# A change to a kernel

A Trainium2 kernel in raw Bass. Each change is traced through the code before it is run; then its result is given, and at the end why.

## The inputs

From the reference program:

~~~python
kernel_name = 'mk_seq_postln_d1_jaxref_r4_2bd950'
~~~

The reference program's inputs, by name, type and shape:

~~~text
L0_attn_x: float32 [2, 2048, 256]
L0_attn_time_decay: float32 [256]
L0_attn_time_first: float32 [256]
L0_attn_time_mix_k: float32 [1, 1, 256]
L0_attn_time_mix_v: float32 [1, 1, 256]
L0_attn_time_mix_r: float32 [1, 1, 256]
L0_attn_Wk: float32 [256, 256]
L0_attn_Wv: float32 [256, 256]
L0_attn_Wr: float32 [256, 256]
L0_attn_Wo: float32 [256, 256]
L0_ffn_W1: float32 [8, 256, 1024]
L0_ffn_b1: float32 [8, 1024]
L0_ffn_W2: float32 [8, 1024, 256]
L0_ffn_b2: float32 [8, 256]
L0_ffn_Wg: float32 [256, 8]
L0_ffn_bg: float32 [8]
~~~

## The kernel

This version passes the check below. Parts that the changes do not touch are left out, as marked.

~~~python
from contextlib import ExitStack, nullcontext
import numpy as np
import concourse.bass as bass
from concourse import mybir
ALU = mybir.AluOpType
ACT = mybir.ActivationFunctionType
AX = mybir.AxisListType
F32 = mybir.dt.float32
F32R = mybir.dt.float32r
I32 = mybir.dt.int32
U32 = mybir.dt.uint32
P = 128
class Step:
# ... lines 14 to 20 left out
    def fixed(self):
        return self.m is None
    @property
    def number(self):
# ... lines 25 to 38 left out
    def upto(self, each, n=None):
        n = each if n is None else n
        if self.fixed:
            return self.off * each + n
        return self.m * (self.every * each) + (self.off * each + n)
def build(nc, x, decay, first, mix_k, mix_v, mix_r, wkT, wvT, wrT, woT, w1, b1, w2, b2, wgT, bg, out):
    B, T, C = x.shape
    E, _, F = w1.shape
    CC = C // P
    TC = 256
    NCH = T // TC
    TH = TC // P
    J = B * TH
    N = B * TC
    W = CC * N
    TOKENS = B * T
    BLK = 256
# ... lines 56 to 59 left out
    DUMMY = E * REGION
    REC = C + 1
    NOWHERE = 1 << 20
    FC = F // P
    PIECES = T // P
    RING = 4
# ... lines 66 to 71 stand in the diff
    x1d = nc.dram_tensor("x1_dram", (B, T, C), F32, kind="Internal").ap()
    with ExitStack() as ctx:
        def sb(name, shape, dt=F32, where=ctx):
            return where.enter_context(nc.sbuf_tensor(name, shape, dt))
        def sem(name):
            return ctx.enter_context(nc.semaphore(name))
        ident = sb("ident", [P, P])
        before = sb("before", [P, P])
# ... lines 80 to 82 left out
        decay_c = consts_c[:, 3 * CC:4 * CC]
        first_c = consts_c[:, 4 * CC:5 * CC]
# ... lines 85 to 89 left out
        dest_all = sb("dest_all", [P, NCH * J * 2], I32)
        half_neg = sb("half_neg", [P, J])
        eps_b = sb("eps_b", [P, J])
        top2 = sb("top2", [P, NCH, J, 2])
        score = sb("score", [P, NCH * J, 2])
        score_t = sb("score_t", [P, NCH * J, 2])
        pad_rec = sb("pad_rec", [P, REC])
# ... lines 97 to 100 left out
        ends_f = sb("ends_f", [1, E])
        starts_f = sb("starts_f", [1, E])
        rowbase = sb("rowbase", [1, E])
        pad_row = sb("pad_row", [1, E], I32)
        ends = sb("ends", [1, E], I32)
        RECS = J * 2 * REC
        staging = sb("staging", [P, max(WE, 2 * RECS)])
        raw = staging[:, 0:WE]
        rec = [staging[:, n * RECS:(n + 1) * RECS].rearrange("p (j k c) -> p j k c", j=J, k=2) for n in range(2)]
        block_f = sb("block_f", [1, BLOCKS, E])
        past_s = sb("past_s", [1, BLOCKS, E])
        past_e = sb("past_e", [1, BLOCKS, E])
        block_row = sb("block_row", [1, BLOCKS])
        row_f = sb("row_f", [1, BLOCKS])
        ex_f = sb("ex_f", [1, BLOCKS])
# ... lines 116 to 124 left out
        shift = sb("shift", [P, 2, J])
        neg_mean = sb("neg_mean", [P, J])
        stats = sb("stats", [P, J, 6])
        mv = sb("mv", [P, J, 2])
        phase_a = ExitStack()
        sb("w_slot0_place", [P, 2 * WE], F32, phase_a)
        xin = [sb(f"xin{n}", [P, B, TH, C], F32, phase_a) for n in range(2)]
        xres = [sb(f"xres{n}", [P, B, TH, C], F32, phase_a) for n in range(2)]
        xh = [sb(f"xh{n}", [P, CC, B, TC + 2], F32R, phase_a) for n in range(2)]
        xl = [sb(f"xl{n}", [P, CC, B, TC + 2], F32R, phase_a) for n in range(2)]
        wq = sb("wq", [P, 3, 2, 2, CC, C], F32R, phase_a)
        wo = sb("wo", [P, CC, C], F32, phase_a)
        wg = sb("wg", [P, CC, E], F32, phase_a)
        w_row = sb("w_row", [P, CC, TC], F32, phase_a)
# ... lines 139 to 159 stand in the diff
        x1T = sb("x1T", [P, CC, N], F32, phase_a)
        m8 = sb("m8", [P, J, 8], F32, phase_a)
# ... lines 162 to 173 left out
        xT_ps = ps("xT_ps", [P, CC, N], phase_a)
        k_ps = ps("k_ps", [P, CC, N], phase_a)
        vr_ps = [ps(f"vr_ps{n}", [P, N], phase_a) for n in range(2)]
# ... lines 177 to 182 left out
        wx = sb("wx", [P, 2, 2, WE], F32R)
# ... lines 184 to 206 left out
        carried = sem("carried")
        bias1_done, top2_done = sem("bias1_done"), sem("top2_done")
        consts_in, gate_in, raw_in = sem("consts_in"), sem("gate_in"), sem("raw_in")
        weights_in = [sem(f"weights_in{n}") for n in range(3)]
        consts_turned = sem("consts_turned")
        made, made2, padded = sem("made"), sem("made2"), sem("padded")
        setup_act, setup_dve = sem("setup_act"), sem("setup_dve")
        scaled = [sem(f"scaled{n}") for n in range(3)]
        w_hi, w_lo = sem("w_hi"), sem("w_lo")
        xin_in = [sem(f"xin_in{n}") for n in range(2)]
# ... lines 217 to 226 stand in the diff
        dest_done, cnt_done = sem("dest_done"), sem("cnt_done")
        x1T_done, x1T_out, lg_done = sem("x1T_done"), sem("x1T_out"), sem("lg_done")
        route, rank_done, slots = sem("route"), sem("rank_done"), sem("slots")
        rec_out = [sem(f"rec_out{n}") for n in range(2)]
        x1_out = [sem(f"x1_out{n}") for n in range(2)]
        table, table_done, pads_out = sem("table"), sem("table_done"), sem("pads_out")
        bias_in, hi_done, weights_ready = sem("bias_in"), sem("hi_done"), sem("weights_ready")
        bias1_in, bias1_turned = sem("bias1_in"), sem("bias1_turned")
        rec_in = [sem(f"rec_in{n}") for n in range(RING)]
        y_out = [sem(f"y_out{n}") for n in range(RING)]
        tx_done, txh_done, txl_done = sem("tx_done"), sem("txh_done"), sem("txl_done")
        mm1_done, act_done = sem("mm1_done"), sem("act_done")
        aTh_done, aTl_done = sem("aTh_done"), sem("aTl_done")
        mm2_done, y_done = [sem(f"mm2_done{n}") for n in range(BH)], sem("y_done")
        exp_done, score_done = sem("exp_done"), sem("score_done")
        yy_in = [sem(f"yy_in{n}") for n in range(RING)]
        res_out = [sem(f"res_out{n}") for n in range(RING)]
        xx_in, y2_done, c_sum2 = sem("xx_in"), sem("y2_done"), sem("c_sum2")
        c_sum, c_bn, c_mv, c_var, c_rstd, c_res = (sem(n) for n in ("c_sum", "c_bn", "c_mv", "c_var", "c_rstd", "c_res"))
# ... lines 246 to 248 left out
        def chunks(eng, body):
            plain = lambda n: Step(None, n, 2, NCH)
            for n in range(-2, 2):
                body(plain(n))
            with eng.Fori(1, NCH // 2 - 1) as m:
                body(Step(m, 0, 2, NCH))
                body(Step(m, 1, 2, NCH))
            for n in range(NCH - 2, NCH + 2):
# ... lines 257 to 277 left out
        def column(i, b, k):
            at = (i.off // TH * J + b * TH + i.off % TH) * 2 + k
            return at if i.fixed else i.m * (i.every // TH * J * 2) + at
        def after(eng, semaphore, value):
            if not isinstance(value, int) or value > 0:
                eng.wait_ge(semaphore, value)
        def take_wait(eng):
            eng.sem_inc(carried, 1)
        def load_chunk(sp, to, ap, i, done):
            for b in range(B):
                sp.dma_start(to[:, b], ap[b, bass.ds(i.number * TC, TC), :].rearrange("(h p) c -> p h c", p=P)).then_inc(done, 16)
        def store_chunk(sp, ap, i, rows, done):
            for b in range(B):
                sp.dma_start(ap[b, bass.ds(i.number * TC, TC), :].rearrange("(h p) c -> p h c", p=P), rows[:, b]).then_inc(done, 16)
        def phase_b_may_start(eng):
            eng.wait_ge(table_done, 1)
            for n in range(2):
                eng.wait_ge(rec_out[n], NCH // 2 * REC_DMAS + BG)
                eng.wait_ge(x1_out[n], NCH // 2 * B * 16 + BG)
        def wscaled_of(n):
            return wscaled[n][:].rearrange("p c b t -> p (c b t)").rearrange("p (a c d) -> p a c d", a=2, c=CC)
        def scale_matrix(eng, n):
            eng.wait_ge(weights_in[n], 16)
            src = wraw[n][:].rearrange("p c b t -> p (c b t)")
            for a, factor in ((0, unmix_c), (1, mix_c)):
                for cc in range(CC):
                    eng.tensor_scalar(wscaled_of(n)[:, a, cc, :], src[:, cc * C:(cc + 1) * C], factor[:, n, cc:cc + 1], 0.0,
                                      ALU.mult, ALU.add).then_inc(scaled[n], 1)
        block = ctx.enter_context(nc.Block())
# ... lines 307 to 322 stand in the diff
            sp.dma_start(wo[:], woT.rearrange("(c p) d -> p c d", p=P)).then_inc(gate_in, 16)
            sp.dma_start(wg[:], wgT.rearrange("(c p) e -> p c e", p=P)).then_inc(gate_in, 16)
            def load_raw(e):
                sp.dma_start(raw[:, 0:W1E].rearrange("p (c f) -> p c f", c=CC),
                             w1[e].rearrange("(c p) f -> p c f", p=P)).then_inc(raw_in, 16)
                sp.dma_start(raw[:, W1E:WE].rearrange("p (c d) -> p c d", c=FC),
# ... lines 329 to 333 left out
            def step(i):
# ... lines 335 to 338 left out
                if (i - 2).exists:
                    sp.wait_ge(x1_done, (i - 2).upto(J))
# ... lines 341 to 343 left out
                if c.exists:
                    store_chunk(sp, x1d, c, rec[c.slot][:, :, 0, 0:C].rearrange("p (b h) c -> p b h c", b=B), x1_out[c.slot])
            chunks(sp, step)
            sp.wait_ge(table, 2)
            for e in range(E):
                row = sp.value_load(pad_row[0:1, e:e + 1], min_val=0, max_val=DUMMY - BLK)
                sp.dma_start(xs[bass.ds(row, BLK), :].rearrange("(h p) c -> p h c", p=P),
                             pad_rec[:].unsqueeze(1).broadcast_to([P, BH, REC])).then_inc(pads_out, 16)
            phase_b_may_start(sp)
            sp.wait_ge(weights_ready, 1)
            sp.wait_ge(rec_in[0], 16)
            load_raw(1)
            sp.dma_start(b2_b[:], b2.rearrange("(a e) c -> a (e c)", a=1).broadcast_to([P, E * C])).then_inc(bias_in, 16)
            for e in range(2, E):
                sp.wait_ge(weights_ready, e)
# ... lines 359 to 369 left out
            def load_outputs(i):
                sp.dma_start(yy[i.slot][:], ys_t[:, bass.ds(i.number * P, P), :].rearrange("b p c -> p b c")).then_inc(yy_in[i.slot], 16)
            def store_results(i):
                sp.wait_ge(c_res, i.upto(B))
                sp.dma_start(out[:, bass.ds(i.number * P, P), :].rearrange("b p c -> p b c"), res[i.slot][:]).then_inc(res_out[i.slot], 16)
# ... lines 375 to 392 left out
        def _(pool):
            pool.memset(ident[:], 0.0).then_inc(made, 1)
# ... lines 395 to 399 left out
            pool.affine_select(out=ident[:], in_=ident[:], compare_op=ALU.not_equal, fill=1.0, base=0,
# ... lines 401 to 407 left out
            for i in range(NCH):
                pool.iota(dest_all[:, i * 2 * J:(i + 1) * 2 * J], [[2 * T, B], [2 * P, TH], [1, 2]],
                          base=2 * TC * i, channel_multiplier=2).then_inc(made2, 1)
            pool.memset(xh[0][:, :, :, 0:1].bitcast(F32), 0.0).then_inc(xh_done, 1)
            pool.memset(xl[0][:, :, :, 0:1].bitcast(F32), 0.0).then_inc(xl_done, 1)
            pool.memset(pad_rec[:, 0:C], 0.0).then_inc(padded, 1)
            pool.memset(pad_rec[:, C:REC].bitcast(I32), NOWHERE).then_inc(padded, 1)
            def split(e):
                pool.wait_ge(raw_in, 32 * (e + 1))
                pool.tensor_scalar(wx[:, e % 2, 0, :], raw, 1.0, 0.0, ALU.mult, ALU.add).then_inc(hi_done, 1)
                pool.wait_ge(hi_done, e + 1)
                pool.tensor_tensor(wx[:, e % 2, 1, :], raw, wx[:, e % 2, 0, :].bitcast(F32),
                                   ALU.subtract).then_inc(weights_ready, 1)
            pool.wait_ge(setup_dve, 2)
            scale_matrix(pool, 1)
            scale_matrix(pool, 2)
            pool.iota(block_f[:], [[1, BLOCKS], [0, E]], base=0, channel_multiplier=0,
                      allow_small_or_imprecise_dtypes=True).then_inc(made, 1)
            pool.iota(block_row[:], [[BLK, BLOCKS]], base=-DUMMY, channel_multiplier=0,
                      allow_small_or_imprecise_dtypes=True).then_inc(made, 1)
            pool.wait_ge(padded, 2)
            for n in range(2):
                pool.dma_start(xs[DUMMY + 64 * n:DUMMY + 64 * n + 64, :], pad_rec[64 * n:64 * n + 64, :]).then_inc(rec_out[n], 16)
            pool.wait_ge(raw_in, 32)
            pool.tensor_scalar(wx[:, 0, 0, :], raw, 1.0, 0.0, ALU.mult, ALU.add).then_inc(hi_done, 1)
# ... lines 433 to 452 stand in the diff
                    pool.tensor_tensor(var_e[:], mv[:, :, 1], eps_b[:], ALU.add).then_inc(vare_done, 1)
                    pool.tensor_scalar(neg_mean[:], mv[:, :, 0], -1.0, 0.0, ALU.mult, ALU.add).then_inc(vare_done, 1)
# ... lines 455 to 457 left out
                    pool.tensor_tensor(shift[:, c.slot, :], neg_mean[:], rstd[:, c.slot, :], ALU.mult).then_inc(rstd_done, 1)
                c = i - 2
                if c.exists:
# ... lines 461 to 464 left out
                    for j in range(J):
                        for k in range(2):
                            n = 2 * j + k
                            pool.indirect_dma_start(
                                xs, bass.IndirectOffsetOnAxis(ap=slot_i[c.slot][:, n:n + 1], axis=0),
                                rec[c.slot][:, j, k, :], None, bounds_check=DUMMY - 1,
# ... lines 471 to 492 left out
            def norm_step(i):
# ... lines 494 to 497 left out
                pool.tensor_tensor(var_e[:, 0:B], mv_c[n][:, :, 1], eps_b[:, 0:B], ALU.add).then_inc(c_var, 1)
# ... lines 499 to 502 left out
                pool.tensor_tensor(shift_c[n][:], neg_mean[:, 0:B], rstd_c[n][:], ALU.mult).then_inc(c_rstd, 1)
            pieces(pool, norm_step)
        @block.tensor
        def _(pe):
            pe.wait_ge(made2, 7 + NCH)
            pe.wait_ge(consts_in, 5 * 16)
            pe.transpose(small_ps[:, 256:256 + 5 * CC], const_rows[:], ident[0:5 * CC, 0:5 * CC]).then_inc(consts_turned, 1)
            def turn_biases():
                pe.wait_ge(bias1_in, 16)
                pe.wait_ge(setup_dve, 1)
                pe.transpose(small_ps[:, 256:256 + E * FC], b1_rows[:], ident[0:E * FC, 0:E * FC]).then_inc(bias1_turned, 1)
            def transpose_x(c):
# ... lines 515 to 518 left out
                for cc in range(CC):
                    for j in range(J):
                        ins = pe.transpose(xT_ps[:, cc, j * P:(j + 1) * P],
                                           xin[c.slot][:, j // TH, j % TH, cc * P:(cc + 1) * P], ident[:])
                    ins.then_inc(xT_done, 1)
            def project(c, mat, oc, out_ps):
                terms = [(cc, now, a, b) for cc in range(CC) for now in range(2)
                         for a, b in ((0, xh), (0, xl), (1, xh))]
                for n, (cc, now, part, xpart) in enumerate(terms):
                    ins = pe.matmul(out_ps.rearrange("p (b t) -> p b t", b=B), wq[:, mat, now, part, cc, oc * P:(oc + 1) * P],
                                    xpart[c.slot][:, cc, :, now:now + TC],
                                    start=n == 0, stop=n == len(terms) - 1)
                return ins
            def out_project(c, b):
                for h in range(TH):
                    for cc in range(CC):
                        ins = pe.matmul(wo_ps[:, h, :], mixed[:, cc, b, h * P:(h + 1) * P], wo[:, cc, :],
                                        start=cc == 0, stop=cc == CC - 1)
                ins.then_inc(wo_done, 1)
            def score_rows(c):
                if c.exists:
                    pe.wait_ge(x1T_out, c.upto(CC))
                    pe.wait_ge(dest_done, c.upto(1))
                    pe.matmul(lg_ps, ones[0:1, :], bg_b[0:1, :].unsqueeze(1).broadcast_to([1, J, E]), start=True, stop=False)
                    for j in range(J):
                        for cc in range(CC):
                            ins = pe.matmul(lg_ps[:, j, :], x1T[:, cc, j * P:(j + 1) * P], wg[:, cc, :],
# ... lines 546 to 575 stand in the diff
                        if (i + 2).exists:
                            transpose_x(i + 2)
                    c = i - 1
                    if c.exists:
                        if n == 0:
                            if c.fixed and c.number == 0:
                                pe.wait_ge(gate_in, 48)
                            after(pe, res_done, (c - 1).upto(2))
                        else:
                            pe.wait_ge(res_done, c.upto(2, 1))
                        pe.wait_ge(mixed_done, c.upto(B, n + 1))
                        out_project(c, n)
                if i.fixed and i.number == -2:
                    turn_biases()
                if i.fixed and i.number >= NCH:
                    score_rows(i - 2)
                c = i - 2
                if c.exists:
                    pe.wait_ge(route, c.upto(ROUTE1))
                    pe.matmul(rank_ps, before[:], picks[:], start=True, stop=False)
                    for j in range(J - 1):
                        pe.matmul(rank_ps[:, j + 1:J, :], ones[:], picks[:, j:j + 1, :].broadcast_to([P, J - 1 - j, E]),
                                  start=False, stop=False)
                    pe.matmul(rank_ps, ones[:], seen[:].unsqueeze(1).broadcast_to([P, J, E]), start=False, stop=True).then_inc(rank_done, 1)
# ... lines 600 to 612 stand in the diff
                for b in range(FC // 2):
                    after(pe, act_done, (t - 1).upto(FC, 2 * b + 2))
                    for f in range(2):
                        terms = [(cc, part, a) for cc in range(CC) for part, a in ((0, xTh), (0, xTl), (1, xTh))]
                        for k, (cc, part, xpart) in enumerate(terms):
                            off = cc * F + (2 * b + f) * P
                            ins = pe.matmul(hT_ps[b][:, f, :], wx[:, s, part, off:off + P], xpart[t.slot % 2][:, cc, :],
                                            start=k == 0, stop=k == len(terms) - 1)
                    ins.then_inc(mm1_done, 1)
            def product2(t, s, h):
                terms = [(fc, a, b) for fc in range(FC) for a, b in ((aTh, 0), (aTh, 1), (aTl, 0))]
                for k, (fc, apart, part) in enumerate(terms):
                    off = W1E + fc * C
                    ins = pe.matmul(y_ps[h], apart[t.slot % 2][:, fc, h * P:(h + 1) * P], wx[:, s, part, off:off + C],
                                    start=k == 0, stop=k == len(terms) - 1)
                ins.then_inc(mm2_done[h], 1)
            used = blocks_in_use(pe)
            def block_step(t):
                u = t + 2
                if u.exists:
                    with if_used(pe, used, u):
                        pe.wait_ge(rec_in[u.slot], u.turn(16, 16))
                        after(pe, txl_done, (u - 1).upto(1))
                        for cc in range(CC):
                            for h in range(BH):
                                ins = pe.transpose(xT2_ps[:, cc, h * P:(h + 1) * P], recs[u.slot][:, h, cc * P:(cc + 1) * P], ident[:])
                        ins.then_inc(tx_done, 1)
                u = t + 1
                if u.exists:
                    with if_used(pe, used, u):
# ... lines 643 to 645 left out
                        pe.wait_ge(weights_ready, expert + 1)
# ... lines 647 to 650 left out
                if t.exists:
                    with if_used(pe, used, t):
# ... lines 653 to 659 left out
                        if t.fixed and t.number == 0:
# ... lines 661 to 664 left out
                        else:
                            full = pe.value_load(full_t[0:1, bass.ds(t.number, 1)], min_val=0, max_val=1)
# ... lines 667 to 675 left out
        def _(act):
            act.wait_ge(setup_dve, 1)
            act.activation(decay_c, decay_c, ACT.Exp).then_inc(setup_act, 1)
            def upper_weights(n):
                act.wait_ge(scaled[n], 2 * CC)
                act.activation(wq[:, n, :, 0, :, :], wscaled_of(n), ACT.Copy).then_inc(w_hi, 1)
            upper_weights(0)
# ... lines 683 to 718 stand in the diff
                    after(act, k_done, (c - 2).upto(CC))
                    if not c.fixed or c.number > 0:
# ... lines 721 to 723 left out
                    for cc in range(CC):
                        act.activation(xh[c.slot][:, cc, :, 1:TC + 1], xT_ps[:, cc, :].rearrange("p (b t) -> p b t", b=B),
                                       ACT.Copy).then_inc(xh_done, 1)
                c = i - 2
                if c.exists:
                    act.wait_ge(x1_done, c.upto(J))
# ... lines 730 to 736 stand in the diff
                                       ACT.Sigmoid).then_inc(gate_out, 1)
                if i.exists:
                    act.wait_ge(den_done, i.upto(1))
                    after(act, mixed_done, (i - 1).upto(B))
                    act.activation(r0[:], den[:], ACT.Ln).then_inc(ln_done, 1)
                    act.wait_ge(ln_done, i.upto(1))
                    act.activation(r0[:], r0[:], ACT.Exp, scale=-1.0).then_inc(r0_done, 1)
                c = i - 1
                if c.exists:
# ... lines 746 to 748 left out
                    for j in range(J):
                        act.activation(rec[c.slot][:, j, 0, 0:C], xres[c.slot][:, j // TH, j % TH, :], ACT.Identity,
                                       bias=shift[:, c.slot, j:j + 1], scale=rstd[:, c.slot, j:j + 1]).then_inc(x1_done, 1)
# ... lines 752 to 754 left out
                if i.fixed and i.number == -2:
# ... lines 756 to 760 left out
            def load_records(u):
                row = act.value_load(row_t[0:1, bass.ds(u.number, 1)], min_val=0, max_val=DUMMY)
                act.dma_start(recs[u.slot][:], xs[bass.ds(row, BLK), :].rearrange("(h p) c -> p h c", p=P)).then_inc(rec_in[u.slot], 16)
            load_records(Step(None, 0, RING, BLOCKS))
            act.wait_ge(score_done, 1)
            act.activation(score_t[:, :, 0:1], score_t[:, :, 0:1], ACT.Exp).then_inc(exp_done, 1)
            def activate(u, expert, func):
                for b in range(FC // 2 + 1):
                    if b < FC // 2:
                        act.wait_ge(mm1_done, u.upto(FC // 2, b + 1))
                        after(act, aTl_done, (u - 1).upto(FC // 2, b + 1))
                        for f in range(2):
                            act.activation(act_T[:, 2 * b + f, :], hT_ps[b][:, f, :], func,
                                           bias=b1_c[:, bass.ds(expert * FC + (2 * b + f), 1)]).then_inc(act_done, 1)
# ... lines 775 to 795 left out
            def second_outputs(i):
# ... lines 797 to 799 left out
                for b in range(B):
                    act.activation(y2[i.slot][:, b, :], yy[i.slot][:, b, C:2 * C], ACT.Copy,
                                   scale=flat[:, bass.ds(column(i, b, 1), 1)]).then_inc(y2_done, 1)
# ... lines 803 to 806 left out
            def normalise(i):
# ... lines 808 to 810 left out
                for b in range(B):
                    act.activation(res[i.slot][:, b, :], zz[i.slot][:, b, :], ACT.Identity,
                                   bias=shift_c[i.slot][:, b:b + 1], scale=rstd_c[i.slot][:, b:b + 1]).then_inc(c_res, 1)
# ... lines 814 to 817 left out
        def _(dve):
            dve.wait_ge(consts_turned, 1)
            dve.tensor_copy(consts_c[:], small_ps[:, 256:256 + 5 * CC]).then_inc(setup_dve, 1)
            dve.wait_ge(setup_dve, 1)
            dve.tensor_scalar(unmix_c[:], mix_c, -1.0, 1.0, ALU.mult, ALU.add).then_inc(setup_dve, 1)
            dve.wait_ge(setup_dve, 2)
            scale_matrix(dve, 0)
            def lower_weights(n):
                dve.wait_ge(w_hi, n + 1)
                dve.tensor_tensor(wq[:, n, :, 1, :, :], wscaled_of(n), wq[:, n, :, 0, :, :].bitcast(F32), ALU.subtract).then_inc(w_lo, 1)
            lower_weights(0)
            def finish_setup():
                lower_weights(1)
                lower_weights(2)
# ... lines 832 to 841 stand in the diff
            def stabilise(i):
                if i.fixed and i.number == 0:
                    dve.memset(o_all[:, :, :, 0:1], LOWEST).then_inc(o_carry, 1)
                else:
                    dve.wait_ge(o_done, (i - 1).upto(CC * B))
                    dve.tensor_copy(o_all[:, :, :, 0:1], o_all[:, :, :, TC:TC + 1]).then_inc(o_carry, 1)
                dve.wait_ge(o_carry, i.upto(1))
                dve.wait_ge(k_done, i.upto(CC))
                for cc in range(CC):
                    for b in range(B):
                        dve.tensor_tensor_scan(o_all[:, cc, b, 1:TC + 1], w_row[:, cc, :],
# ... lines 853 to 881 stand in the diff
                take_wait(dve)
                for j in range(J):
# ... lines 884 to 888 left out
                dve.tensor_copy(top2[:].rearrange("p i j k -> p (i j k)")[:, bass.ds(c.number * (2 * J), 2 * J)].rearrange(
# ... lines 890 to 893 left out
                dve.tensor_tensor(hot[:], expert_no[:].unsqueeze(1).unsqueeze(1).broadcast_to([P, J, 2, E]),
                                  idxf[:].unsqueeze(3).broadcast_to([P, J, 2, E]), ALU.is_equal).then_inc(route, 1)
# ... lines 896 to 918 stand in the diff
                if not c.fixed or c.number > 0:
                    dve.wait_ge(xl_done, (c - 1).upto(CC + 1))
                    dve.tensor_copy(xl[c.slot][:, :, :, 0:1],
                                    xl[1 - c.slot][:, :, :, TC:TC + 1].bitcast(F32)).then_inc(xl_done, 1)
                for cc in range(CC):
# ... lines 924 to 935 stand in the diff
                    dve.bn_stats(stats[:, j, :], xres[c.slot][:, j // TH, j % TH, :]).then_inc(bn_done, 1)
                dve.wait_ge(bn_done, c.upto(J))
# ... lines 938 to 940 left out
            def place(c):
                dve.wait_ge(rank_done, c.upto(1))
                dve.tensor_tensor(rank[:], rank_ps, region_no[:].unsqueeze(1).broadcast_to([P, J, E]), ALU.add).then_inc(slots, 1)
                dve.tensor_reduce(newly[:], picks[:].rearrange("p j e -> p e j"), AX.X, ALU.add).then_inc(slots, 1)
                dve.wait_ge(slots, c.upto(ROUTE2, 2))
                dve.tensor_tensor(spread[:], hot[:], rank[:].unsqueeze(2).broadcast_to([P, J, 2, E]), ALU.mult).then_inc(slots, 1)
                dve.wait_ge(slots, c.upto(ROUTE2, 3))
                dve.tensor_tensor(seen[:], seen[:], newly[:], ALU.add).then_inc(slots, 1)
                dve.wait_ge(slots, c.upto(ROUTE2, 4))
                dve.tensor_reduce(slot_f[:], spread[:], AX.X, ALU.add).then_inc(slots, 1)
                dve.wait_ge(slots, c.upto(ROUTE2, 5))
                dve.tensor_copy(slot_i[c.slot][:].rearrange("p (j k) -> p j k", j=J), slot_f[:]).then_inc(slots, 1)
            def label(c):
                dve.wait_ge(rec_out[c.slot], c.turn(REC_DMAS, BG))
                dve.tensor_copy(rec[c.slot][:, :, :, C:REC].bitcast(I32),
                                dest_all[:, bass.ds(c.number * (2 * J), 2 * J)].rearrange("p (j k a) -> p j k a", j=J, a=1)
# ... lines 957 to 961 left out
            def add_residual(c, b):
# ... lines 963 to 965 left out
                dve.tensor_tensor(xres[c.slot][:, b], wo_ps[:], xres[c.slot][:, b], ALU.add).then_inc(res_done, 1)
# ... lines 967 to 1090 left out
            last = Step(None, PIECES - 1, RING, PIECES)
# ... lines 1092 to 1111 left out
~~~

## The check

Each version is built for the chip and then run in the instruction-level simulator with its race detector on. The run must end, and the outputs must be finite and agree with the reference within bounds. A version can fail by a data race, a semaphore race, a deadlock, NaN or inf, wrong values, a read of memory that it has not written, or a refusal by the build. The simulator fills memory that was never written with NaN and refuses most reads of bytes that still belong to an earlier tile. The race detector takes semaphore waits and drains, with what follows from them, as order. Queue order serves between TensorE's matmuls and transposes, except in the row-tile case below; on another engine it does not order a compute instruction's write after an earlier compute instruction's read, whatever the distance. It also counts as data races, when nothing orders them, two engines on one PSUM bank and 32-partition quadrant, reads included; two matmuls from different row tiles of one tiling mode into one bank and quadrant; and two Pool instructions in which different Q7 cores both read or both write the same 16 partitions, the cores being counted from each operand's start partition. A wait on an engine's compute instruction covers its earlier compute instructions. Most reads of SBUF or PSUM bytes last written under another tensor's name are refused, padding included.

## Change 1, to the kernel above

~~~diff
--- before.py
+++ after.py
@@ -66,6 +66,7 @@
     W1E, W2E = CC * F, FC * C
     WE = W1E + W2E
     LOWEST = -1e38
+    CAP = float(2 ** 60)
     EPS = 1e-5
     xs = nc.dram_tensor("records_dram", (DUMMY + BLK, REC), F32, kind="Internal").ap()
     ys = nc.dram_tensor("expert_out_dram", (2 * TOKENS, C), F32, kind="Internal").ap()
@@ -139,21 +140,20 @@
         o_all = sb("o_all", [P, CC, B, TC + 1], F32, phase_a)
         p_all = sb("p_all", [P, CC, B, TC + 1], F32, phase_a)
         q_all = sb("q_all", [P, CC, B, TC + 1], F32, phase_a)
-        s_buf = sb("s_buf", [P, CC, B, TC], F32, phase_a)
-        A1 = sb("A1", [P, CC, B, TC], F32, phase_a)
-        B1 = sb("B1", [P, CC, B, TC], F32, phase_a)
-        A2 = sb("A2", [P, CC, B, TC], F32, phase_a)
-        B2 = sb("B2", [P, CC, B, TC], F32, phase_a)
+        nd = sb("nd", [P, CC, B, TC], F32, phase_a)
+        bonus = sb("bonus", [P, CC, B, TC], F32, phase_a)
+        A2 = sb("A2", [P, CC, B, TC + 1], F32, phase_a)
+        B2 = sb("B2", [P, CC, B, TC + 1], F32, phase_a)
         v = [sb(f"v{n}", [P, CC, B, TC], F32, phase_a) for n in range(2)]
         gate = [sb(f"gate{n}", [P, CC, B, TC], F32, phase_a) for n in range(2)]
-        b2v = sb("b2v", [P, CC, B, TC], F32, phase_a)
-        bv = sb("bv", [P, CC, B, TC], F32, phase_a)
+        b2v = sb("b2v", [P, CC, B, TC + 1], F32, phase_a)
+        ev = sb("ev", [P, CC, B, TC], F32, phase_a)
         num = sb("num", [P, CC, B, TC], F32, phase_a)
         den = sb("den", [P, CC, B, TC], F32, phase_a)
         r0 = sb("r0", [P, CC, B, TC], F32, phase_a)
         newton = sb("newton", [P, CC, B, TC], F32, phase_a)
         mixed = newton
-        wraw = [s_buf, A1, B1]
+        wraw = [nd, bonus, ev]
         wscaled = [num, den, r0]
         const_rows = sb("const_rows", [5 * CC, P], F32, phase_a)
         b1_rows = sb("b1_rows", [E * FC, P], F32, phase_a)
@@ -217,10 +217,10 @@
         xres_in = [sem(f"xres_in{n}") for n in range(2)]
         xT_done, xh_done, xl_done = sem("xT_done"), sem("xh_done"), sem("xl_done")
         vr_done, k_done, v_out, gate_out = sem("vr_done"), sem("k_done"), sem("v_out"), sem("gate_out")
-        o_carry, o_done, s_done, d3_done, d2_done = (sem(n) for n in ("o_carry", "o_done", "s_done", "d3_done", "d2_done"))
-        relu_done, a1_done, b1_done, a2_done, b2_done = (sem(n) for n in ("relu_done", "a1_done", "b1_done", "a2_done", "b2_done"))
+        o_carry, o_done, nd_done, nd_opening = (sem(n) for n in ("o_carry", "o_done", "nd_done", "nd_opening"))
+        relu_done, a2_done, b2_done, bonus_done = (sem(n) for n in ("relu_done", "a2_done", "b2_done", "bonus_done"))
         qp_carry, q_done, p_done = sem("qp_carry"), sem("q_done"), sem("p_done")
-        b2v_done, bv_done, aq_done, den_done, num_done = (sem(n) for n in ("b2v_done", "bv_done", "aq_done", "den_done", "num_done"))
+        b2v_done, ev_done, den_done, num_done, gated_done = (sem(n) for n in ("b2v_done", "ev_done", "den_done", "num_done", "gated_done"))
         ln_done, r0_done, div_done, mixed_done = sem("ln_done"), sem("r0_done"), sem("div_done"), sem("mixed_done")
         wo_done, res_done, bn_done, mv_done = sem("wo_done"), sem("res_done"), sem("bn_done"), sem("mv_done")
         vare_done, rstd_done, x1_done, rec2_done = sem("vare_done"), sem("rstd_done"), sem("x1_done"), sem("rec2_done")
@@ -307,16 +307,16 @@
         @block.sync
         def _(sp):
             plain = lambda n: Step(None, n, 2, NCH)
-            for n, row in enumerate([m.rearrange("a b (c p) -> (a b c) p", p=P) for m in (mix_v, mix_r, mix_k)] +
+            for n, row in enumerate([m.rearrange("a b (c p) -> (a b c) p", p=P) for m in (mix_k, mix_v, mix_r)] +
                                     [v.rearrange("(c p) -> c p", p=P) for v in (decay, first)]):
                 sp.dma_start(const_rows[n * CC:(n + 1) * CC, :], row).then_inc(consts_in, 16)
             def load_matrix(n, w):
                 sp.dma_start(wraw[n][:].rearrange("p c b t -> p (c b t)")[:, 0:CC * C].rearrange("p (c d) -> p c d", c=CC),
                              w.rearrange("(c p) d -> p c d", p=P)).then_inc(weights_in[n], 16)
-            load_matrix(0, wvT)
+            load_matrix(0, wkT)
             load_chunk(sp, xin[0], x, plain(0), xin_in[0])
-            load_matrix(1, wrT)
-            load_matrix(2, wkT)
+            load_matrix(1, wvT)
+            load_matrix(2, wrT)
             sp.dma_start(bg_b[:], bg.rearrange("(a e) -> a e", a=1).broadcast_to([P, E])).then_inc(gate_in, 16)
             sp.dma_start(b1_rows[:], b1.rearrange("e (c p) -> (e c) p", p=P)).then_inc(bias1_in, 16)
             load_chunk(sp, xin[1], x, plain(1), xin_in[1])
@@ -433,20 +433,6 @@
             pool.wait_ge(hi_done, 1)
             pool.tensor_tensor(wx[:, 0, 1, :], raw, wx[:, 0, 0, :].bitcast(F32), ALU.subtract).then_inc(weights_ready, 1)
             def step(i):
-                if i.exists:
-                    pool.wait_ge(b2_done, i.upto(1))
-                    pool.wait_ge(v_out, i.upto(CC))
-                    after(pool, p_done, (i - 1).upto(CC * B))
-                    pool.tensor_tensor(b2v[:], B2[:], v[i.slot][:], ALU.mult).then_inc(b2v_done, 1)
-                    pool.wait_ge(b1_done, i.upto(1))
-                    after(pool, num_done, (i - 1).upto(2))
-                    pool.tensor_tensor(bv[:], B1[:], v[i.slot][:], ALU.mult).then_inc(bv_done, 1)
-                    pool.wait_ge(a1_done, i.upto(1))
-                    pool.wait_ge(q_done, i.upto(CC * B))
-                    after(pool, mixed_done, (i - 1).upto(B))
-                    pool.tensor_tensor(den[:], A1[:], q_all[:, :, :, 0:TC], ALU.mult).then_inc(aq_done, 1)
-                    pool.wait_ge(aq_done, i.upto(1))
-                    pool.tensor_tensor(den[:], den[:], B1[:], ALU.add).then_inc(den_done, 1)
                 c = i - 1
                 if c.exists:
                     pool.wait_ge(mv_done, c.upto(J))
@@ -546,30 +532,34 @@
                                             start=False, stop=j == J - 1 and cc == CC - 1)
                     ins.then_inc(lg_done, 1)
             def step(i):
-                for n in range(CC):
-                    c = i + 1
-                    if c.exists:
-                        if n == 0:
-                            if c.fixed and c.number == 0:
-                                pe.wait_ge(w_lo, 1)
-                            pe.wait_ge(xl_done, c.upto(CC + 1))
+                c = i + 1
+                if c.exists:
+                    if c.fixed and c.number == 0:
+                        pe.wait_ge(w_lo, 1)
+                    pe.wait_ge(xl_done, c.upto(CC + 1))
+                    after(pe, nd_done, i.upto(CC))
+                    for oc in range(CC):
+                        project(c, 0, oc, k_ps[:, oc, :]).then_inc(k_done, 1)
+                    if c.fixed and c.number == 0:
+                        pe.wait_ge(w_lo, 2)
+                    for n in range(CC):
                         after(pe, gate_out, i.upto(CC, n + 1))
-                        project(c, 0, n, vr_ps[n][:]).then_inc(vr_done, 1)
-                    c = i - 2
-                    if c.exists and n == CC - 1:
-                        pe.wait_ge(x1_done, c.upto(J))
-                        for cc in range(CC):
-                            for j in range(J):
-                                ins = pe.transpose(xT_ps[:, cc, j * P:(j + 1) * P],
-                                                   rec[c.slot][:, j, 0, cc * P:(cc + 1) * P], ident[:])
-                            ins.then_inc(x1T_done, 1)
+                        project(c, 1, n, vr_ps[n][:]).then_inc(vr_done, 1)
+                c = i - 2
+                if c.exists:
+                    pe.wait_ge(x1_done, c.upto(J))
+                    for cc in range(CC):
+                        for j in range(J):
+                            ins = pe.transpose(xT_ps[:, cc, j * P:(j + 1) * P],
+                                               rec[c.slot][:, j, 0, cc * P:(cc + 1) * P], ident[:])
+                        ins.then_inc(x1T_done, 1)
                 for n in range(CC):
                     c = i + 1
                     if c.exists:
                         if c.fixed and c.number == 0:
-                            pe.wait_ge(w_lo, 2)
+                            pe.wait_ge(w_lo, 3)
                         pe.wait_ge(v_out, c.upto(CC, n + 1))
-                        project(c, 1, n, vr_ps[n][:]).then_inc(vr_done, 1)
+                        project(c, 2, n, vr_ps[n][:]).then_inc(vr_done, 1)
                     if n == 0:
                         if not i.fixed or i.number < NCH:
                             score_rows(i - 2)
@@ -600,13 +590,6 @@
                     if c.fixed and c.number == NCH - 1:
                         pe.wait_ge(slots, c.upto(ROUTE2, 4))
                         pe.matmul(cnt_ps, ones[:], seen[:], start=True, stop=True).then_inc(cnt_done, 1)
-                c = i + 1
-                if c.exists:
-                    if c.fixed and c.number == 0:
-                        pe.wait_ge(w_lo, 3)
-                    after(pe, d2_done, i.upto(1))
-                    for oc in range(CC):
-                        project(c, 2, oc, k_ps[:, oc, :]).then_inc(k_done, 1)
             chunks(pe, step)
             phase_b_may_start(pe)
             def product1(t, s):
@@ -683,36 +666,30 @@
             def copy_v(c, cc):
                 act.wait_ge(vr_done, c.upto(2 * CC, cc + 1))
                 if cc == 0:
-                    after(act, bv_done, (c - 2).upto(1))
+                    after(act, ev_done, (c - 2).upto(1))
                 act.activation(v[c.slot][:, cc], vr_ps[cc][:].rearrange("p (b t) -> p b t", b=B), ACT.Copy).then_inc(v_out, 1)
             def step(i):
+                if i.exists:
+                    act.wait_ge(nd_done, i.upto(CC))
+                    after(act, p_done, (i - 1).upto(1))
+                    act.activation(A2[:, :, :, 1:TC + 1], nd[:], ACT.Relu, scale=-1.0).then_inc(relu_done, 1)
+                    act.activation(B2[:, :, :, 1:TC + 1], nd[:], ACT.Relu).then_inc(relu_done, 1)
+                    act.wait_ge(relu_done, i.upto(2, 1))
+                    act.activation(A2[:, :, :, 1:TC + 1], A2[:, :, :, 1:TC + 1], ACT.Exp, scale=-1.0).then_inc(a2_done, 1)
+                    act.wait_ge(relu_done, i.upto(2))
+                    act.activation(B2[:, :, :, 1:TC + 1], B2[:, :, :, 1:TC + 1], ACT.Exp, scale=-1.0).then_inc(b2_done, 1)
+                    after(act, ev_done, (i - 1).upto(1))
+                    for cc in range(CC):
+                        act.activation(bonus[:, cc], nd[:, cc], ACT.Exp, scale=-1.0, bias=first_c[:, cc:cc + 1]).then_inc(bonus_done, 1)
                 c = i + 1
                 if c.exists:
-                    copy_v(c, 0)
-                if i.exists:
-                    act.wait_ge(s_done, i.upto(CC))
-                    after(act, num_done, (i - 1).upto(2, 1))
-                    after(act, den_done, (i - 1).upto(1))
-                    act.activation(A1[:], s_buf[:], ACT.Relu).then_inc(relu_done, 1)
-                    act.activation(B1[:], s_buf[:], ACT.Relu, scale=-1.0).then_inc(relu_done, 1)
+                    for cc in range(CC):
+                        copy_v(c, cc)
                 c = i - 2
                 if c.exists:
                     for cc in range(CC):
                         act.wait_ge(x1T_done, c.upto(CC, cc + 1))
                         act.activation(x1T[:, cc, :], xT_ps[:, cc, :], ACT.Copy).then_inc(x1T_out, 1)
-                if i.exists:
-                    act.wait_ge(d3_done, i.upto(1))
-                    for cc in range(CC):
-                        act.activation(A2[:, cc], A2[:, cc], ACT.Exp, bias=decay_c[:, cc:cc + 1]).then_inc(a2_done, 1)
-                    act.wait_ge(d2_done, i.upto(1))
-                    act.activation(B2[:], B2[:], ACT.Exp).then_inc(b2_done, 1)
-                c = i + 1
-                if c.exists:
-                    copy_v(c, 1)
-                if i.exists:
-                    act.wait_ge(relu_done, i.upto(2))
-                    act.activation(B1[:], B1[:], ACT.Exp, scale=-1.0).then_inc(b1_done, 1)
-                    act.activation(A1[:], A1[:], ACT.Exp, scale=-1.0).then_inc(a1_done, 1)
                 c = i + 2
                 if c.exists:
                     act.wait_ge(xT_done, c.upto(CC))
@@ -730,7 +707,7 @@
                     act.activation(rec[c.slot][:, :, 1, 0:C], rec[c.slot][:, :, 0, 0:C], ACT.Copy).then_inc(rec2_done, 1)
                 c = i + 1
                 if c.exists:
-                    after(act, mixed_done, (c - 2).upto(B))
+                    after(act, gated_done, (c - 2).upto(1))
                     for cc in range(CC):
                         act.wait_ge(vr_done, c.upto(2 * CC, CC + cc + 1))
                         act.activation(gate[c.slot][:, cc], vr_ps[cc][:].rearrange("p (b t) -> p b t", b=B),
@@ -832,10 +809,12 @@
                 dve.wait_ge(setup_act, 1)
                 dve.tensor_scalar(decay_c, decay_c, -1.0, None, ALU.mult).then_inc(setup_dve, 1)
                 dve.wait_ge(setup_dve, 3)
+                dve.tensor_tensor(first_c, first_c, decay_c, ALU.add).then_inc(setup_dve, 1)
+                dve.memset(A2[:, :, :, 0:1], 0.0).then_inc(setup_dve, 1)
                 for cc in range(CC):
                     dve.tensor_copy(w_row[:, cc, :], decay_c[:, cc:cc + 1].broadcast_to([P, TC])).then_inc(setup_dve, 1)
                 dve.memset(seen[:], 0.0).then_inc(setup_dve, 1)
-                dve.wait_ge(setup_dve, 4 + CC)
+                dve.wait_ge(setup_dve, 6 + CC)
                 dve.wait_ge(made2, 7 + NCH)
                 dve.wait_ge(bias1_turned, 1)
                 dve.tensor_copy(b1_c[:], small_ps[:, 256:256 + E * FC]).then_inc(bias1_done, 1)
@@ -853,29 +832,28 @@
                                                k_ps[:, cc, b * TC:(b + 1) * TC], o_all[:, cc, b, 0:1],
                                                ALU.add, ALU.max).then_inc(o_done, 1)
                 dve.wait_ge(o_done, i.upto(CC * B))
-                after(dve, relu_done, (i - 1).upto(2))
+                after(dve, bonus_done, (i - 1).upto(CC))
+                opening = i.fixed and i.number == 0
                 for cc in range(CC):
-                    dve.scalar_tensor_tensor(out=s_buf[:, cc], in0=k_ps[:, cc, :].rearrange("p (b t) -> p b t", b=B),
-                                             scalar=first_c[:, cc:cc + 1], in1=o_all[:, cc, :, 0:TC],
-                                             op0=ALU.add, op1=ALU.subtract).then_inc(s_done, 1)
-                dve.tensor_tensor(A2[:], o_all[:, :, :, 0:TC], o_all[:, :, :, 1:TC + 1], ALU.subtract).then_inc(d3_done, 1)
-                after(dve, b2v_done, (i - 1).upto(1))
-                dve.tensor_tensor(B2[:], k_ps[:].rearrange("p c (b t) -> p c b t", b=B), o_all[:, :, :, 1:TC + 1],
-                                  ALU.subtract).then_inc(d2_done, 1)
+                    dve.scalar_tensor_tensor(out=nd[:, cc], in0=o_all[:, cc, :, 0:TC], scalar=decay_c[:, cc:cc + 1],
+                                             in1=k_ps[:, cc, :].rearrange("p (b t) -> p b t", b=B),
+                                             op0=ALU.add, op1=ALU.subtract).then_inc(nd_opening if opening else nd_done, 1)
+                if opening:
+                    dve.wait_ge(nd_opening, CC)
+                    for cc in range(CC):
+                        dve.tensor_scalar(nd[:, cc, :, 0:1].rearrange("p b t -> p (b t)"), first_c[:, cc:cc + 1].broadcast_to([P, B]),
+                                          0.0, None, ALU.min).then_inc(nd_done, 1)
             def divide(c):
                 dve.wait_ge(r0_done, c.upto(1))
                 after(dve, wo_done, (c - 1).upto(2))
                 dve.tensor_tensor(newton[:], den[:], r0[:], ALU.mult).then_inc(div_done, 1)
-                dve.wait_ge(div_done, c.upto(3, 1))
+                dve.wait_ge(div_done, c.upto(2, 1))
                 dve.scalar_tensor_tensor(out=newton[:], in0=newton[:], scalar=2.0, in1=r0[:],
                                          op0=ALU.subtract, op1=ALU.mult).then_inc(div_done, 1)
-                dve.wait_ge(div_done, c.upto(3, 2))
-                dve.wait_ge(num_done, c.upto(2))
-                dve.tensor_tensor(newton[:], num[:], newton[:], ALU.mult).then_inc(div_done, 1)
-                dve.wait_ge(div_done, c.upto(3))
-                dve.wait_ge(gate_out, c.upto(CC))
+                dve.wait_ge(div_done, c.upto(2))
+                dve.wait_ge(gated_done, c.upto(1))
                 for b in range(B):
-                    dve.scalar_tensor_tensor(out=mixed[:, :, b, :], in0=newton[:, :, b, :], scalar=-1.0, in1=gate[c.slot][:, :, b, :],
+                    dve.scalar_tensor_tensor(out=mixed[:, :, b, :], in0=newton[:, :, b, :], scalar=-1.0, in1=num[:, :, b, :],
                                              op0=ALU.mult, op1=ALU.mult).then_inc(mixed_done, 1)
             def choose(c):
                 dve.wait_ge(lg_done, c.upto(1))
@@ -896,23 +874,22 @@
                 dve.wait_ge(route, c.upto(ROUTE1, 2 + 2 * J))
                 dve.tensor_tensor(picks[:], hot[:, :, 0, :], hot[:, :, 1, :], ALU.add).then_inc(route, 1)
             def accumulate(i):
-                dve.wait_ge(a2_done, i.upto(CC))
+                if i.fixed and i.number == 0:
+                    dve.memset(B2[:, :, :, 0:1], 0.0).then_inc(qp_carry, 1)
+                    dve.memset(b2v[:, :, :, 0:1], 0.0).then_inc(qp_carry, 1)
+                else:
+                    dve.wait_ge(p_done, (i - 1).upto(1))
+                    dve.tensor_copy(B2[:, :, :, 0:1], q_all[:, :, :, TC:TC + 1]).then_inc(qp_carry, 1)
+                    dve.tensor_copy(b2v[:, :, :, 0:1], p_all[:, :, :, TC:TC + 1]).then_inc(qp_carry, 1)
                 dve.wait_ge(b2_done, i.upto(1))
-                if i.fixed and i.number == 0:
-                    dve.memset(q_all[:, :, :, 0:1], 0.0).then_inc(qp_carry, 1)
-                    dve.memset(p_all[:, :, :, 0:1], 0.0).then_inc(qp_carry, 1)
-                else:
-                    dve.wait_ge(aq_done, (i - 1).upto(1))
-                    dve.tensor_copy(q_all[:, :, :, 0:1], q_all[:, :, :, TC:TC + 1]).then_inc(qp_carry, 1)
-                    dve.tensor_copy(p_all[:, :, :, 0:1], p_all[:, :, :, TC:TC + 1]).then_inc(qp_carry, 1)
+                dve.wait_ge(v_out, i.upto(CC))
+                dve.tensor_tensor(b2v[:, :, :, 1:TC + 1], B2[:, :, :, 1:TC + 1], v[i.slot][:], ALU.mult).then_inc(b2v_done, 1)
+                row = lambda a: a[:].rearrange("p c b t -> p (c b t)")
+                dve.wait_ge(a2_done, i.upto(1))
                 dve.wait_ge(qp_carry, i.upto(2))
-                for all_, add, done in ((q_all, B2, q_done), (p_all, b2v, p_done)):
-                    if all_ is p_all:
-                        dve.wait_ge(b2v_done, i.upto(1))
-                    for cc in range(CC):
-                        for b in range(B):
-                            dve.tensor_tensor_scan(all_[:, cc, b, 1:TC + 1], A2[:, cc, b, :], add[:, cc, b, :],
-                                                   all_[:, cc, b, 0:1], ALU.mult, ALU.add).then_inc(done, 1)
+                dve.tensor_tensor_scan(row(q_all), row(A2), row(B2), 0.0, ALU.mult, ALU.add).then_inc(q_done, 1)
+                dve.wait_ge(b2v_done, i.upto(1))
+                dve.tensor_tensor_scan(row(p_all), row(A2), row(b2v), 0.0, ALU.mult, ALU.add).then_inc(p_done, 1)
             def lower_halves(c):
                 dve.wait_ge(xh_done, c.upto(CC + 1))
                 after(dve, k_done, (c - 2).upto(CC))
@@ -924,12 +901,18 @@
                     dve.tensor_tensor(xl[c.slot][:, cc, :, 1:TC + 1], xT_ps[:, cc, :].rearrange("p (b t) -> p b t", b=B),
                                       xh[c.slot][:, cc, :, 1:TC + 1].bitcast(F32), ALU.subtract).then_inc(xl_done, 1)
             def numerator(i):
-                dve.wait_ge(a1_done, i.upto(1))
-                dve.wait_ge(p_done, i.upto(CC * B))
-                dve.tensor_tensor(num[:], A1[:], p_all[:, :, :, 0:TC], ALU.mult).then_inc(num_done, 1)
-                dve.wait_ge(num_done, i.upto(2, 1))
-                dve.wait_ge(bv_done, i.upto(1))
-                dve.tensor_tensor(num[:], num[:], bv[:], ALU.add).then_inc(num_done, 1)
+                dve.wait_ge(bonus_done, i.upto(CC))
+                dve.wait_ge(q_done, i.upto(1))
+                dve.scalar_tensor_tensor(out=den[:], in0=bonus[:], scalar=CAP, in1=q_all[:, :, :, 0:TC],
+                                         op0=ALU.min, op1=ALU.add).then_inc(den_done, 1)
+                dve.scalar_tensor_tensor(out=ev[:], in0=bonus[:], scalar=CAP, in1=v[i.slot][:],
+                                         op0=ALU.min, op1=ALU.mult).then_inc(ev_done, 1)
+                dve.wait_ge(ev_done, i.upto(1))
+                dve.wait_ge(p_done, i.upto(1))
+                dve.tensor_tensor(num[:], ev[:], p_all[:, :, :, 0:TC], ALU.add).then_inc(num_done, 1)
+                dve.wait_ge(num_done, i.upto(1))
+                dve.wait_ge(gate_out, i.upto(CC))
+                dve.tensor_tensor(num[:], num[:], gate[i.slot][:], ALU.mult).then_inc(gated_done, 1)
             def statistics(c):
                 dve.wait_ge(res_done, c.upto(2))
                 for j in range(J):
~~~

### Trace

1. The hunks in order:
 - Constant `CAP` = 2^60.
 - `s_buf, A1, B1, bv` go and `nd, bonus, ev` come. `A2, B2, b2v` grow to TC+1 columns. `wraw` becomes `[nd, bonus, ev]`.
 - Semaphores renamed: `nd_done, nd_opening, bonus_done, ev_done, gated_done`.
 - SP: matrix order becomes k, v, r, for constants and weights.
 - Pool: its `b2v`, `bv` and `den` products go.
 - PE: the k projection moves to the head of a step, v is matrix 1, r is matrix 2; the x1 transposes leave the loop; the tail k block goes.
 - ACT: Relu/Exp of `nd` open the step, then both `copy_v`; `gate` waits for `gated_done`.
 - DVE: setup adds to `first_c` and clears a column of `A2`; `stabilise`, `divide`, `accumulate` and `numerator` are rewritten.

2. Arithmetic. With w the negated decay, nd = o[t-1] + w - k. o[t] = max(o[t-1]+w, k), so the decay factor is exp(min(nd,0)) = exp(-relu(-nd)), which is `A2`. The weight of k is exp(-relu(nd)), which is `B2`. `bonus` = exp(-nd + first + w) = exp(first + k - o[t-1]), because setup did `first_c, first_c, decay_c, ALU.add`. All agree with the removed formulas, whose division by exp(relu) is now a capped exponential.

3. Does the first token give inf from `LOWEST`? Column 0 of `nd` is about -1e38 only until `nd_opening` reaches CC. It is then replaced by min(first_c, 0), and `nd_done` counts only these CC writes. ACT waits for `nd_done` CC. `B2` is exp(0) = 1, `bonus` is finite, q and p are 0, and the ratio is v. The cap keeps `den` near 2^60 before `Ln`. This closes.

4. Flattened scan. Each (cc,b) row has TC+1 elements. `A2` column 0 is 0 and `B2` column 0 is the carry, so output column 0 is 0·previous + carry, and a row does not leak into the next. For chunk 0 the carries are memset; later they are copied from column TC of `q_all` and `p_all`. `den` reads columns 0:TC, the state before t. Every byte has a writer: column 0 from DVE, columns 1.. from ACT or from the `b2v` product. The initial value is 0.0 and the operands lie in SBUF.

5. Setup count: copy 1, unmix 2, negate 3, first 4, memset 5, w_row to 5+CC, seen 6+CC. The wait `6 + CC` matches. The matrix triple is consistent: mix_k with `wkT` at 0, v at 1, r at 2, and `project(c, 0/1/2)` after `w_lo` 1/2/3.

6. The `wraw` and `wscaled` aliases. `nd` is read by DVE's `scale_matrix(0)`; `scaled[0]` to ACT, `w_hi` back to DVE orders the later write. `ev` is read by Pool; DVE's `lower_weights(2)` waits for the corresponding `w_hi`. `den` and `num` were read by lower-weights instructions whose `w_lo` gates PE; `k_done` and `v_out` return that order to DVE before `numerator(0)`. `r0` is written by ACT after `den_done`, which covers DVE's earlier reads.

7. Moving k first: are xh and xl overwritten too early? ACT and DVE guard with `k_done (c - 2)`, which formerly followed v and r and now precedes them. For chunk i+2, slot of chunk i, PE may still be reading xh for r after `k_done(i)`. But ACT's step i-1 waited for `vr_done, c.upto(2 * CC, CC + cc + 1)` with c=i, up to 2CC, before writing the gate of i. Its xh write of i+2 comes in step i, after that wait. DVE's `lower_halves` first waits for `xh_done` of the same c, so it inherits the order. For chunks 0 and 1 there is no earlier user. The suspicion closes on the `vr_done` wait, not on `k_done`.

8. PSUM. `k_ps` for i+1 waits for `nd_done` of i, which covers the earlier scans. `vr_ps[n]` for v waits for `gate_out` of i; for r it waits for `v_out` of i+1. `xT_ps` takes the x1 transposes after `xl_done(i+1)` was waited for at the head of the step; at the tail that wait fell in an earlier step.

9. ACT against DVE. `A2` and `B2` are rewritten after `p_done(i-1)`, which follows the q scan and the `b2v` product. `nd` is rewritten after `bonus_done(i-1)`, later than both Relus. `bonus` waits for `ev_done(i-1)`, after the `den` read. `v` waits for `ev_done(c-2)`, `gate` for `gated_done(c-2)`. Exp in place waits for `relu_done` 1 and 2.

10. DVE against itself, where queue order does not serve. `q_all` is read by `den` of i-1 and rewritten by the scan of i. ACT waited for `den_done(i-1)` in step i-1 before giving `b2_done(i)`, and DVE waits for that. `p_all`: `num_done(i-1)` is waited for by DVE. The carry copies read before the scan, ordered by `qp_carry`. `b2v` waits for `p_done(i-1)`. The o_all carry of i follows the `nd` read of i-1 through ACT's `nd_done` wait and `b2_done(i-1)`. `den` is read by ACT and by `newton`; `r0_done` and `div_done` are waited for in `divide`.

11. `num`: the last reader is now the `mixed` instruction of i-1, where formerly a waited `div_done` covered it. `numerator(i)` writes `num` after `bonus_done(i)`, `q_done`, `ev_done`, `p_done`; the `ev_done` wait covers `mixed` of i-1 if `divide(i-1)` comes before `numerator(i)` in DVE's call order, while ACT waits for `mixed_done(i-1)` only before Ln of i. PE can carry it too: `out_project(i-1, b)` waits for `mixed_done` and raises `wo_done`, which DVE must consume before `add_residual(i-1, b)`. If both residual adds precede `numerator(i)`, the order is complete; `place(i-2)`, through `rank_done`, would serve too, since PE issues it after both out-projections. DVE's call order is left out, so this stays possible rather than shown.

12. Deadlock. PE step i needs `nd_done(i)`, which needs `k_done(i)` from step i-1; `gate_out(i)` from ACT step i-1; `x1_done(i-2)` from ACT step i-1; and `v_out(i+1)` from ACT step i, after `nd_done(i)`, `p_done(i-1)`, `ev_done(i-1)`. DVE's `accumulate(i)` needs `b2_done(i)`, which ACT gives before `copy_v` of chunk i+1, and `v_out(i)`. `numerator(i)` needs `gate_out(i)`, already given. No cycle. At the start `w_lo` 3 is now needed before the chunk 1 transposes; `finish_setup` makes 2 and 3 together, and its call and ACT's matching `upper_weights` calls are left out.

13. Legality and space. `nd` takes one PSUM tensor, the other operands are SBUF. Pool touches no PSUM. Seven large tiles become six, three longer by one column, so space falls.

14. Weighing: only step 11 remains, a possible data race hanging on unseen call order. Residual adds between `divide` and `numerator` fit the per-b PE handshake, since PE needs `res_done` 1 before its second half. The riskiest moved read, xh/xl in step 7, closes on ACT's full `vr_done` wait. The forecast is a pass, with a data race on `num` the main alternative.

Verdict before the run: it passes the check (chance of passing: 71 in 100).

### Result

The version failed with a data race.

~~~text
RaceCondition: Single-core race (core 0)
WRITE(staging) without proper synchronization with prior op READ(staging) which is Pool instruction #40, but this WRITE is only synchronized with Pool instructions through #34.
Prior Instruction I-579 :  PL TensorTensor wait:S[hi_done]>=1 out=[dt.float32r@wx_set+4096:[[16384, 128], [1, 4096]]] in=[dt.float32@staging_set:[[4112, 128], [1, 4096]], dt.float32@wx_set:[[16384, 128], [1, 4096]]] op=AluOpType.subtract  update:S[weights_ready]++1
Current Instruction I-10391 : DVE TensorCopy wait:S[rec_out0]>=16 out=[dt.int32@staging_set+256:[[4112, 128], [257, 8]]] in=[dt.int32@dest_all_set:[[64, 128], [1, 8]]]  update:S[dest_done]++1
~~~

## Trying a fix

The message names a Pool read of `staging`, #40: the low-half `pool.tensor_tensor` of expert 0, which reads `raw` and raises `weights_ready`. The DVE write is the `tensor_copy` in `label(0)`; `rec` and `raw` share `staging`. Its `rec_out0` >= 16 counts pad DMAs issued before Pool's two `raw` reads, so it orders neither; DVE is ordered only through #34. Before the change, DVE waited for `b2v_done`, `bv_done` and `aq_done`, raised by Pool after #40. Change 1 removed those Pool products and hence that order. The repair tried here orders DVE after `weights_ready` 1. `label` is the first place that needs it; a wait in setup would stall DVE earlier. The order only suspected in step 11, on `num`, gets a `mixed_done` wait in `numerator` as well.

~~~diff
--- before.py
+++ after.py
@@ -902,4 +902,5 @@
                                       xh[c.slot][:, cc, :, 1:TC + 1].bitcast(F32), ALU.subtract).then_inc(xl_done, 1)
             def numerator(i):
+                after(dve, mixed_done, (i - 1).upto(B))
                 dve.wait_ge(bonus_done, i.upto(CC))
                 dve.wait_ge(q_done, i.upto(1))
@@ -935,4 +936,6 @@
                 dve.tensor_copy(slot_i[c.slot][:].rearrange("p (j k) -> p j k", j=J), slot_f[:]).then_inc(slots, 1)
             def label(c):
+                if c.fixed and c.number == 0:
+                    dve.wait_ge(weights_ready, 1)
                 dve.wait_ge(rec_out[c.slot], c.turn(REC_DMAS, BG))
                 dve.tensor_copy(rec[c.slot][:, :, :, C:REC].bitcast(I32),
~~~

`weights_ready` 1 is raised by the reported read, and covers the earlier Pool read of `raw`; later labels follow in DVE order. The failing write has static operands, so chunk 0 is likely a fixed step and takes the wait. Pool's setup needs nothing from `label`, so a cycle is unlikely. The `mixed_done` wait counts DVE instructions of the previous chunk, likely issued before. The main risk is another order that the removed Pool semaphores carried, around `mv` or `slot_i`. Chance of passing: 77 in 100.

The patched version passed the check.

The run confirms that the patched version passes; it was not run on a chip. The `weights_ready` wait cures the fault and keeps the whole change, giving up the freedom of `label(0)`, and of DVE's work behind it, to run beside Pool's split. That `label(0)` takes the fixed branch, that ACT's writes of `rec` are ordered, and that before the change DVE met one of the removed waits ahead of `label(0)`, rests on left-out lines. The `mixed_done` wait was not tested alone and may add more order than needed.

## Why change 1 failed

The rule that decides comes from the check: a write must be ordered after another engine's read of the same bytes, by semaphore waits or drains or by what follows from them. The Trainium skill's architecture overview calls unsynchronised access by independent engines a real hazard. Before the change, the waits for Pool's products protected these lines, because a wait on an engine's compute instruction covers its earlier compute instructions. If the write lands before the subtraction has read those columns, low weight halves of expert 0 there are computed from index bits, so a chip can give wrong values (not run).

The trace in hindsight. No step visited `staging`. Step 1 noted "Pool: its `b2v`, `bv` and `den` products go", but no later step asked what else their semaphores ordered. Step 9 and step 10 checked only buffers the new lines name, on the assumption that the removed waits protected only their own operands.

The printed lines `raw = staging[:, 0:WE]` and `rec = [staging[...` show the overlap. The `pool.wait_ge(hi_done, 1)` and the subtraction after it, which end Pool's setup, show a read of `raw`. `dve.wait_ge(rec_out[c.slot], c.turn(REC_DMAS, BG))` in `label` shows a wait that an earlier Pool DMA satisfies.

Step 14's claim that "only step 11 remains" was therefore false: the order between Pool's read of `raw` and DVE's write of `rec` was also open. Its forecast of a pass was false too. It ranked the `num` suspicion of step 11 as the main alternative, but the message names another pair. The patched version adds a wait for `num` as well, so its pass does not settle whether that suspicion was a real race.

To carry over. When a change moves work off an engine and drops cross-engine waits, list everything that engine did earlier which those waits also covered, above all its accesses to buffers with two views, and for each one that a later access conflicts with, find an order that remains.
